# A change to a kernel

A Trainium2 kernel in raw Bass. Each change is traced through the code before it is run; then its result is given, and at the end why.

## The inputs

From the reference program:

~~~python
kernel_name = 'mk_cond_seq_d2_seqx_r8_97dd11'
~~~

The reference program's inputs, by name, type and shape:

~~~text
x: float32 [16, 128, 144]
cond_1152: float32 [16, 144]
L0_cond_W_qkv: float32 [144, 432]
L0_cond_b_qkv: float32 [432]
L0_cond_W_proj: float32 [144, 144]
L0_cond_b_proj: float32 [144]
L0_cond_W_fc1: float32 [144, 576]
L0_cond_b_fc1: float32 [576]
L0_cond_W_fc2: float32 [576, 144]
L0_cond_b_fc2: float32 [144]
L0_cond_W_ada: float32 [144, 864]
L0_cond_b_ada: float32 [864]
L1_cond_P: float32 [144, 64]
L1_cond_W: float32 [2016, 144]
L1_cond_b: float32 [2016]
~~~

## The kernel

This version passes the check below. Parts that the changes do not touch are left out, as marked.

~~~python
from contextlib import ExitStack
from math import factorial
import concourse.bass as bass
from concourse import mybir
ALU = mybir.AluOpType
ACT = mybir.ActivationFunctionType
AX = mybir.AxisListType
F32 = mybir.dt.float32
BF16 = mybir.dt.bfloat16
I32 = mybir.dt.int32
class Links:
    def __init__(self, eng, sem, apart=None):
        self.eng, self.sem, self.base, self.n, self.apart = eng, sem, 0, 0, apart
    def link(self, ins):
        self.n += 1
        ins.then_inc(self.sem, 1)
        wait(self.eng, self.sem, self.base + self.n, self.apart)
    def mark(self, ins):
        self.n += 1
        ins.then_inc(self.sem, 1)
        return self.n
    def need(self, mark):
        wait(self.eng, self.sem, self.base + mark, self.apart)
# ... lines 24 to 38 left out
def wait(eng, sem, value, apart=None):
    if isinstance(value, int) and value <= 0:
        return
    eng.wait_ge(sem, value)
    if apart is not None and not isinstance(value, int):
        eng.sem_inc(apart, 1)
def adaln_block_then_rotation(nc, x, cond, W_qkv, b_qkv, W_proj, b_proj, W_fc1, b_fc1, W_fc2, b_fc2,
                              W_ada, b_ada, P, W, bvec, gates_dram, out):
    B, L, C = x.shape
    H = 16
    D = C // H
    FF = W_fc1.shape[1]
    RD = P.shape[1]
    NSK = W.shape[0]
    EPS = 1e-6
    SCALE = float(D) ** -0.5
    C1, C2 = 128, C - 128
    K2 = C2 + 1
    SL = 32
    NC = B // 2
# ... lines 59 to 70 left out
    with ExitStack() as ctx:
        def sb(name, shape, dt=F32):
            return ctx.enter_context(nc.sbuf_tensor(name, shape, dt))
        def sem(name):
            return ctx.enter_context(nc.semaphore(name))
        banks = ctx.enter_context(nc.psum_tensor("banks", [128, 8, 512], F32))
        bank = [banks[:, i, :] for i in range(8)]
# ... lines 78 to 87 left out
        wskT1, wskT2 = sb("wskT1", [C1, NSK]), sb("wskT2", [128, NSK])
        p1, p2 = sb("p1", [C1, 2, RD]), sb("p2", [C2, 2, RD])
        ident = sb("ident", [128, 128])
# ... lines 91 to 93 left out
        upper = sb("upper", [128, RD])
        negmask = sb("negmask", [128, RD])
        zeros = sb("zeros", [128, 128])
        eye8 = sb("eye8", [128, 8, RD])
        mhalf = sb("mhalf", [128, B])
        mtwo = sb("mtwo", [128, 1])
# ... lines 100 to 105 stand in the diff
        stats = sb("stats", [128, B, 6])
        mv = sb("mv", [128, B, 2])
        rstd = sb("rstd", [128, B])
        xn = sb("xn", [128, C])
        hT1, hT2 = sb("hT1", [C1, 128]), sb("hT2", [128, 128])
        qstk = [sb(f"qstk{p}", [128, H, SL]) for p in range(2)]
        kstk = sb("kstk", [128, H, SL])
        QT, QM = sb("QT", [128, 4, 128]), sb("QM", [128, 4, 128])
        KT = [sb(f"KT{p}", [128, 4, 128]) for p in range(3)]
        V = [sb(f"V{p}", [128, H, VS]) for p in range(3)]
        E = sb("E", [128, 2, 4, 2, 128])
        Osb = sb("Osb", [128, 256])
        rsum = sb("rsum", [128, H])
# ... lines 119 to 144 left out
        A0, Bm = sb("A0", [128, NC, RD]), sb("Bm", [128, NC, RD])
        Dm = sb("Dm", [128, NC, RD])
        Xm = sb("Xm", [128, NC, RD])
        Ym = sb("Ym", [128, NC, RD])
        N1, N2, N3 = sb("N1", [128, NC, RD]), sb("N2", [128, NC, RD]), sb("N3", [128, NC, RD])
        evenL, evenH = sb("evenL", [128, NC, RD]), sb("evenH", [128, NC, RD])
        oddL, oddH = sb("oddL", [128, NC, RD]), sb("oddH", [128, NC, RD])
        rowsq = sb("rowsq", [128, NC])
        fro = sb("fro", [128, NC])
        over = sb("over", [128, NC, XSQ])
        limit, halving = sb("limit", [128, XSQ]), sb("halving", [128, XSQ])
        nsc = sb("nsc", [128, NC])
        mstep = sb("mstep", [128, NC])
        flag = sb("flag", [1, 2], I32)
        s_ldc, s_lda, s_ldb, s_ldq, s_ldp, s_ldm, s_ldP = (
# ... lines 160 to 166 stand in the diff
        k_id, k_zero, k_all, k_pad, k_fill, k_more, k_head = (
            sem(n) for n in ("k_id", "k_zero", "k_all", "k_pad", "k_fill", "k_more", "k_head"))
        s_sil, s_sTp, s_sT, s_adaP, s_mod, s_gsb, s_wTp, s_wTd1, s_wTd2, s_vP, s_v = (
            sem(n) for n in ("s_sil", "s_sTp", "s_sT", "s_adaP", "s_mod", "s_gsb", "s_wTp", "s_wTd1", "s_wTd2", "s_vP", "s_v"))
        s_LP, s_L, s_LTp, s_rsq, s_frp, s_anyp, s_flag = (
            sem(n) for n in ("s_LP", "s_L", "s_LTp", "s_rsq", "s_frp", "s_anyp", "s_flag"))
        s_Bs, s_Np, s_N, s_ev, s_od, s_high, s_Y, s_X, s_Xp, s_xsp, s_xs, s_xd, s_R, s_Bm, s_fro = (
            sem(n) for n in ("s_Bs", "s_Np", "s_N", "s_ev", "s_od", "s_high", "s_Y", "s_X", "s_Xp", "s_xsp", "s_xs", "s_xd", "s_R", "s_Bm", "s_fro"))
        s_Gp, s_Z, s_var1, s_rstd1, s_var2, s_rstd2 = (
            sem(n) for n in ("s_Gp", "s_Z", "s_var1", "s_rstd1", "s_var2", "s_rstd2"))
        (s_xn, s_xnT, s_hT, s_qkv, s_stk, s_V, s_kT, s_KT, s_qT, s_QT, s_S, s_max, s_qmT, s_qz, s_QM, s_ST, s_E, s_pv, s_O, s_Ot,
         s_on, s_OnT, s_oT, s_proj, s_pr, s_x1, s_st1) = (
            sem(n) for n in ("s_xn", "s_xnT", "s_hT", "s_qkv", "s_stk", "s_V", "s_kT", "s_KT", "s_qT", "s_QT", "s_S", "s_max",
                             "s_qmT", "s_qz", "s_QM", "s_ST", "s_E", "s_pv", "s_O", "s_Ot", "s_on", "s_OnT", "s_oT", "s_proj",
                             "s_pr", "s_x1", "s_st1"))
        s_zm, s_Grow, s_Gstep, s_root, s_Brow, s_Bstep = (
            sem(n) for n in ("s_zm", "s_Grow", "s_Gstep", "s_root", "s_Brow", "s_Bstep"))
        s_diag, s_dred, s_usc, s_ETp, s_ET, s_UTp, s_UT, s_Up, s_U, s_Mp, s_M = (
            sem(n) for n in ("s_diag", "s_dred", "s_usc", "s_ETp", "s_ET", "s_UTp", "s_UT", "s_Up", "s_U", "s_Mp", "s_M"))
        (m_xn, m_xnT, m_hT, m_h2, m_f4, m_fc1, m_gT, m_fc2, m_tmp, m_x2, m_x2r, m_x2T, m_xT, m_xT2, m_z, m_zT, m_rot, m_out, m_gb, m_x1b) = (
            sem(n) for n in ("m_xn", "m_xnT", "m_hT", "m_h2", "m_f4", "m_fc1", "m_gT", "m_fc2", "m_tmp", "m_x2", "m_x2r", "m_x2T",
# ... lines 188 to 192 left out
        s_rep, s_repP, s_mod2r = (sem(n) for n in ("s_rep", "s_repP", "s_mod2r"))
# ... lines 194 to 196 left out
            return within(b, -2, B - 3)
        def prepares(b):
            return within(b, -1, B - 2)
        def scoring(b):
            return within(b, 0, B - 1)
        def weighing(b):
# ... lines 203 to 218 stand in the diff
            return isinstance(b, int) and SQUARE <= b < SQUARE + SQ
        def scored(n):
            return banks[:, 0:4, 0:256]
        block = ctx.enter_context(nc.Block())
        @block.sync
        def _(sp):
            sp.dma_start(cond_sb[:, :], cond).then_inc(s_ldc, 16)
            for p in range(2):
                sp.dma_start(p1[:, p, :], P[0:C1, :]).then_inc(s_ldP, 16)
                sp.dma_start(p2[:, p, :], P[C1:C, :]).then_inc(s_ldP, 16)
            wv = W.rearrange("(k p) c -> p k c", p=WP)
            xv = x.rearrange("b t c -> t b c")
            def load_x(n):
                sp.dma_start(x_all[:, 4 * n:4 * n + 4, :], xv[:, 4 * n:4 * n + 4, :]).then_inc(s_ldx[n], 16)
            load_x(0)
            for n in range(4):
                sp.dma_start(wskew[:, 4 * n:4 * n + 4, :], wv[:, 4 * n:4 * n + 4, :]).then_inc(s_ldw[n], 16)
            for n in range(1, 4):
                load_x(n)
            sp.wait_ge(k_pool, 8)
            sp.dma_start(wskT2[C2:K2, :], bvec.rearrange("(a n) -> a n", a=1)).then_inc(s_ldb, 16)
            sp.dma_start(wfc1a[:, :], W_fc1[0:C1, :]).then_inc(s_ldm, 16)
            sp.wait_ge(k_pad, 2)
            sp.dma_start(wfc1b[0:C2, :], W_fc1[C1:C, 128 * FK:FF]).then_inc(s_ldm, 16)
            sp.dma_start(wfc1b[C2:K2, :], b_fc1[128 * FK:FF].rearrange("(a n) -> a n", a=1)).then_inc(s_ldm, 16)
            for k in range(FK):
                cols = slice(128 * k, 128 * k + 128)
                sp.dma_start(wfc1r[32 * k:32 * k + C2, :], W_fc1[C1:C, cols]).then_inc(s_ldm, 16)
                sp.dma_start(wfc1r[32 * k + C2:32 * k + K2, :], b_fc1[cols].rearrange("(a n) -> a n", a=1)).then_inc(s_ldm, 16)
            sp.dma_start(wfc2a[:, :, :], W_fc2[0:128 * FK, :].rearrange("(k p) n -> p k n", p=128)).then_inc(s_ldm, 16)
            sp.wait_ge(k_fill, 5)
            for n in range(2):
                sp.dma_start(wfc2b[FR * n:FR * n + FR, n, :], W_fc2[128 * FK:FF, :]).then_inc(s_ldm, 16)
            sp.dma_start(bfc2[:, :], b_fc2.rearrange("(a n) -> a n", a=1).to_broadcast([128, C])).then_inc(s_ldm, 16)
            sp.wait_ge(k_fill, 6)
            sp.dma_start(wproj1[:, :], W_proj[0:C1, :]).then_inc(s_ldp, 16)
            sp.dma_start(wproj2[0:C2, :], W_proj[C1:C, :]).then_inc(s_ldp, 16)
            sp.dma_start(wproj2[C2:K2, :], b_proj.rearrange("(a n) -> a n", a=1)).then_inc(s_ldp, 16)
            sp.wait_ge(s_gsb, 1)
            sp.dma_start(gates_dram, gates_sb[:, :]).then_inc(s_gst, 16)
            sp.wait_ge(s_gst, 16)
            gd = gates_dram.rearrange("(a b) n -> a (b n)", a=1)
            sp.dma_start(gates[:, :, :].rearrange("p b n -> p (b n)"),
                         gd.to_broadcast([128, B * 2 * C])).then_inc(s_gld, 16)
            sp.wait_ge(k_fill, 8)
# ... lines 264 to 271 stand in the diff
                             x_all[:, 2 * n:2 * n + 2, :]).then_inc(s_out, 16)
            for n in range(B // 2):
                store(n)
            sp.wait_ge(s_out, 16 * (B // 2))
        @block.gpsimd
        def _(pool):
# ... lines 278 to 295 left out
            diagonal(ident[:, :])
# ... lines 297 to 304 left out
            for t, value in ((hT2, 1.0), (qstk[0], 0.0), (qstk[1], 0.0), (kstk, 0.0), (V[0], 0.0), (V[1], 0.0), (V[2], 0.0),
                             (wskT2, 0.0)):
                nc.gpsimd.memset(t[...], value).then_inc(k_pool, 1)
            pool.wait_ge(k_pool, 7)
            nc.gpsimd.memset(kstk[:, :, D:D + 1], 1.0).then_inc(k_stack, 1)
            for p in range(3):
                nc.gpsimd.memset(V[p][:, :, VO + D:VO + D + 1], 1.0).then_inc(k_stack, 1)
# ... lines 312 to 319 left out
            def square_root(k):
                wait(pool, s_Gstep, k + 1)
                at = slice(k, k + 1)
                link(nc.gpsimd.tensor_tensor(root[:, at], rec[:, at], mhalf[:, 0:1], ALU.pow))
                nc.gpsimd.tensor_tensor(nroot2[:, at], root[:, at], mtwo[:, :], ALU.mult).then_inc(s_root, 1)
# ... lines 325 to 342 left out
            def attention(b):
                for q in range(4):
                    if q == 0 and within(b, 3, B + 1):
                        added(b - 3)
                    if STEPS.get((b, q), RD) < RD:
                        square_root(STEPS[b, q])
                        masked_column(STEPS[b, q])
# ... lines 350 to 359 left out
            for k in range(FIRST):
# ... lines 361 to 376 left out
        def _(act):
# ... lines 378 to 388 left out
            def generator_weights(n):
                act.wait_ge(s_wTp, n + 1)
                nc.scalar.activation(wskT1[:, 504 * n:504 * n + 504], bank[2 * (n % 2)][:, 0:504], ACT.Copy).then_inc(s_wTd1, 1)
# ... lines 392 to 394 left out
            def generator_entries(n):
                act.wait_ge(s_vP, n + 1)
# ... lines 397 to 408 left out
            def keys_copied(b):
                act.wait_ge(s_kT, b + 1)
                wait(act, s_ST, 2 * b - 4)
                nc.scalar.activation(KT[b % 3][:, :, :].rearrange("p j t -> p (j t)"), bank[5], ACT.Copy).then_inc(s_KT, 1)
            def queries_copied(b):
                act.wait_ge(s_qT, b + 1)
                wait(act, s_S, 2 * b)
                nc.scalar.activation(QT[:, :, :].rearrange("p j t -> p (j t)"), bank[4], ACT.Copy).then_inc(s_QT, 1)
# ... lines 417 to 420 left out
            def stacked(b):
# ... lines 422 to 424 left out
                def per_head(which):
                    return bank[4][:, C * which:C * which + C].rearrange("p (h d) -> p h d", h=H)
# ... lines 427 to 434 left out
            def attention(b):
# ... lines 436 to 439 left out
                if closing(b):
                    act.wait_ge(s_pv, 2 * b - 2)
                    wait(act, s_Ot, b - 2)
                    nc.scalar.activation(Osb[:, :], bank[6][:, 0:256], ACT.Copy).then_inc(s_O, 1)
# ... lines 444 to 453 left out
                if 0 <= b < ENTRIES:
                    generator_entries(2 * b)
                    generator_entries(2 * b + 1)
                if power(b):
                    evacuated((N1, N2, N3)[b - POWER], 5, s_Np, b - POWER + 1, s_N)
                if squaring(b):
                    evacuated(Xm, 5, s_Xp, b - SQUARE + 1, s_X)
                    evacuated(Ym, 4, s_Xp, b - SQUARE + 1, s_Y)
                if closing(b):
# ... lines 463 to 471 left out
            act.wait_ge(k_pool, 1)
            modulated(0)
            act.wait_ge(k_stack, N_STACK)
# ... lines 475 to 509 left out
        def _(dve):
# ... lines 511 to 517 left out
            fill(sT2[:, :], 1.0)
# ... lines 519 to 524 left out
            fill(A0[:, :, :], 0.0)
# ... lines 526 to 540 left out
            nc.vector.tensor_copy(sT1[:, :], bank[6][0:C1, 0:B]).then_inc(s_sT, 1)
            nc.vector.tensor_copy(sT2[0:C2, :], bank[6][0:C2, B:2 * B]).then_inc(s_sT, 1)
# ... lines 543 to 555 left out
                ins.then_inc(s_var1, 1)
            def modulations(half, src):
                dve.wait_ge(s_adaP, half + 1)
                for m, n, o in ((mod1, C1, 0), (mod2, C2, 2 * B)):
                    nc.vector.tensor_copy(m[:, 2 * half, :], src[0:n, o:o + B]).then_inc(s_mod, 1)
                    TS(m[:, 2 * half + 1, :], src[0:n, o + B:o + 2 * B], 1.0, None, ALU.add).then_inc(s_mod, 1)
# ... lines 562 to 567 stand in the diff
                nc.vector.tensor_copy(wskT2[0:C2, 504 * n:504 * n + 504],
                                      bank[1 + 2 * (n % 2)][0:C2, 0:504]).then_inc(s_wTd2, 1)
# ... lines 570 to 576 stand in the diff
                if part == 0:
                    dve.wait_ge(s_LTp, 1)
                    TT(flat(Bm), bank[5], flat(A0), ALU.subtract).then_inc(s_Bm, 1)
                if part == 1:
                    dve.wait_ge(s_Bm, 1)
                    link(TT(flat(A0), flat(Bm), flat(Bm), ALU.mult))
                if part == 2:
                    nc.vector.tensor_reduce(rowsq[:, :], A0[:, :, :], AX.X, ALU.add).then_inc(s_rsq, 1)
            eye_c = eye2[:, :].rearrange("p (a n) -> p a n", a=1).to_broadcast([128, NC, RD])
            def scaled(part):
                def each(t):
                    return t[:, :].rearrange("p (a i) -> p a i", a=1).to_broadcast([128, NC, XSQ])
                if part == 0:
                    dve.wait_ge(s_frp, 1)
                    nc.vector.tensor_copy(fro[:, :], bank[5][:, 0:NC]).then_inc(s_fro, 1)
                    dve.wait_ge(s_fro, 1)
                    link(TT(over[:, :, :], fro[:, :].rearrange("p (c a) -> p c a", a=1).to_broadcast([128, NC, XSQ]),
                            each(limit), ALU.is_gt))
                if part == 1:
                    link(TT(over[:, :, :], over[:, :, :], each(halving), ALU.mult))
                    link(nc.vector.tensor_reduce(nsc[:, :], over[:, :, :], AX.X, ALU.add))
                if part == 2:
                    link(TS(nsc[:, :], nsc[:, :], -(0.5 ** SQ), 0.5 ** SQ, ALU.mult, ALU.add))
                    TT(Bm[:, :, :], Bm[:, :, :], nsc[:, :].rearrange("p (c a) -> p c a", a=1).to_broadcast([128, NC, RD]),
                       ALU.mult).then_inc(s_Bs, 1)
# ... lines 602 to 631 left out
            def halves_joined(part):
                dve.wait_ge(s_high, 1)
                dve.wait_ge(s_od, 4)
                if part == 0:
                    STT(flat(evenL), bank[5], even(3), flat(evenL), ALU.mult, ALU.add).then_inc(s_ev, 1)
                if part == 1:
                    STT(flat(oddL), bank[4], odd(3), flat(oddL), ALU.mult, ALU.add).then_inc(s_od, 1)
            def exponential(part):
                dve.wait_ge(s_high, 2)
                dve.wait_ge(s_ev, 6)
                if part == 0:
                    TT(flat(Ym), flat(evenL), bank[5], ALU.add).then_inc(s_Y, 1)
                if part == 1:
                    TT(flat(Xm), flat(evenL), bank[5], ALU.subtract).then_inc(s_X, 1)
            def replicas(part):
# ... lines 647 to 650 left out
                nc.vector.tensor_copy(rep[:, :, 0:C2], ident[0:C2, 0:C2].rearrange("p (a n) -> p a n", a=1)
                                      .to_broadcast([C2, FK, C2])).then_inc(s_rep, 1)
                nc.vector.tensor_reduce(onerow[:, :], ident[:, C2:128:32], AX.X, ALU.add).then_inc(s_rep, 1)
                for j in range(4):
                    ins = nc.vector.tensor_reduce(group[:, j:j + 1], ident[:, 32 * j + 32 - C2:32 * j + 32], AX.X, ALU.add)
                link(ins)
            def any_over(part):
# ... lines 658 to 664 left out
                link(nc.vector.tensor_reduce(nsc[0:32, 0:1], bank[4][0:32, NC:2 * NC], AX.X, ALU.add))
                nc.vector.tensor_copy(flag[0:1, 0:1], nsc[0:1, 0:1]).then_inc(s_flag, 1)
            def more_squarings_then_R():
# ... lines 668 to 671 left out
                with dve.If(more_squarings > 0):
                    with dve.Fori(0, XSQ) as i:
# ... lines 674 to 679 left out
                        tb, kb = (t.rearrange("p (c a) -> p c a", a=1).to_broadcast([128, NC, RD]) for t in (take, keep))
                        for M, bk, T in ((Xm, 4, A0), (Ym, 5, Dm)):
                            TT(T[:, :, :], bank[bk][:, :].rearrange("p (c n) -> p c n", c=NC), tb, ALU.mult).then_inc(s_xd, 1)
                            TT(M[:, :, :], M[:, :, :], kb, ALU.mult).then_inc(s_xd, 1)
                        wait(dve, s_xd, 8 * i + 6)
                        TT(flat(Xm), flat(Xm), flat(A0), ALU.add).then_inc(s_xd, 1)
# ... lines 686 to 705 left out
            def eliminations(k):
                G, B = k < RD, k > 0
                if B:
                    j, jp = bass.ds(k - 1, 1), bass.ds(k - 1 + 2 * RD, 1)
                    bkk = bank[7][:, jp]
                    dve.wait_ge(s_Brow, k)
                if G:
                    kk = bass.ds(k, 1)
                    dve.wait_ge(s_Grow, k + 1)
                    got_rec = lk.mark(nc.vector.reciprocal(rec[:, kk], bank[7][:, kk]))
                if B:
                    wait(dve, s_zm, k)
                    got_c = lk.mark(STT(c[:, :], bkk, cG[:, j], zm[:, :], ALU.mult, ALU.subtract))
                    wait(dve, s_root, k)
                    got_sign = lk.mark(TS(cB[:, :], bkk, 0.0, nroot2[:, j], ALU.is_ge, ALU.mult))
                if G:
                    lk.need(got_rec)
                    got_cG = lk.mark(TS(cG[:, kk], Z[:, kk], rec[:, kk], negmask[:, kk], ALU.mult, ALU.mult))
                if B:
                    lk.need(got_sign)
                    got_pivot = lk.mark(STT(w[:, :], cB[:, :], root[:, j], bkk, ALU.add, ALU.subtract))
                if G:
                    lk.need(got_cG)
                    STT(Z[:, 0:2 * RD], bank[7][:, 0:2 * RD], cG[:, kk], Z[:, 0:2 * RD],
                        ALU.mult, ALU.add).then_inc(s_Gstep, 1)
                if B:
                    lk.need(got_pivot)
                    link(nc.vector.reciprocal(w[:, :], w[:, :]))
                    link(STT(cB[:, :], c[:, :], w[:, :], cG[:, j], ALU.mult, ALU.add))
                    STT(Z[:, 2 * RD:3 * RD], bank[7][:, 2 * RD:3 * RD], cB[:, :], Z[:, 2 * RD:3 * RD],
                        ALU.mult, ALU.add).then_inc(s_Bstep, 1)
            def gated(b):
                dve.wait_ge(s_proj, b + 1)
                wait(dve, s_x1, b)
                TT(tmp[:, :], bank[6][:, 256:256 + C], gates[:, b, 0:C], ALU.mult).then_inc(s_pr, 1)
            def statistics(b):
                dve.wait_ge(s_x1, b + 1)
                nc.vector.bn_stats(stats[:, b, :], x_all[:, b, :]).then_inc(s_st1, 1)
# ... lines 744 to 750 stand in the diff
            def variances(first, last):
                dve.wait_ge(s_st1, last)
                for b in range(first, last):
                    ins = nc.vector.bn_aggr(mv[:, b, :], stats[:, b, :])
                ins.then_inc(s_var2, 1)
            def transposed_E():
# ... lines 757 to 774 left out
                dve.wait_ge(s_S, 2 * b + g + 1)
                wait(dve, s_qmT, b - 1)
                nc.vector.tensor_reduce(qstk[b % 2][:, 8 * g:8 * g + 8, D:D + 1].rearrange("p (j r) a -> p r (j a)", r=4),
                                        scored(g).rearrange("p r (j m) -> p r j m", j=2),
                                        AX.X, ALU.max, negate=True).then_inc(s_max, 1)
            def attention(b):
# ... lines 781 to 788 stand in the diff
                        statistics(b - 3)
                    if q == 1 and b == B + 1:
                        modulated_rest(0)
                    if q == 1 and closing(b):
                        divided(b - 2)
                    if q == 1 and b == B + 1:
# ... lines 795 to 799 left out
                    if q == 3 and closing(b):
# ... lines 801 to 817 left out
                        variances(B - 4, B)
                        modulated_rest(3)
                    if b == POWER + 1:
                        first_power(q)
                    if b == POWER + 2:
# ... lines 823 to 832 stand in the diff
                        identities()
                    if q == 2 and b == 2:
# ... lines 835 to 848 stand in the diff
                        any_over(q - 2)
                    if q == 3 and b == 1:
                        dve.wait_ge(s_gld, 16)
            moments(0)
            modulations(0, bank[6])
            eliminations(0)
            normalized(0)
            modulations(1, bank[3])
# ... lines 857 to 869 stand in the diff
                dve.wait_ge(s_Mp, 1)
                for n in range(4):
                    nc.vector.tensor_copy(M_all[:, 2 * n:2 * n + 2, :].rearrange("p s c -> p (s c)"),
                                          bank[n][:, 0:2 * C]).then_inc(s_M, 1)
            def x2_made(b):
# ... lines 875 to 920 left out
        def _(pe):
            mm = nc.tensor.matmul
# ... lines 923 to 926 left out
            mm(bank[7][:, 0:RD], twice(p1[:, :, :]), p1[:, 0, :], start=True, stop=False)
            mm(bank[7][:, 0:RD], twice(p2[:, :, :]), p2[:, 0, :], start=False, stop=True)
            mm(bank[7][:, RD:2 * RD], twice(p1[0:RD, :, :]), ident[0:RD, 0:RD], start=True, stop=True)
            mm(bank[7][0:RD, 2 * RD:2 * RD + C1], p1[:, 0, :], ident[:, :], start=True, stop=True)
            mm(bank[7][0:RD, 2 * RD + C1:2 * RD + C], p2[:, 0, :], ident[0:C2, 0:C2], start=True, stop=True).then_inc(s_Gp, 1)
            pe.wait_ge(s_sil, 2)
            pe.transpose(bank[6][0:C1, 0:B], sil[:, 0:C1], ident[0:B, 0:B])
            pe.transpose(bank[6][0:C2, B:2 * B], sil[:, C1:C], ident[0:B, 0:B]).then_inc(s_sTp, 1)
            def generator_weights(n):
# ... lines 936 to 941 left out
                for j in range(4):
                    pe.transpose(bank[2 * (n % 2)][:, WP * j:WP * j + WP], wskew[:, 4 * n + j, 0:C1], ident[0:WP, 0:WP])
                    ins = pe.transpose(bank[1 + 2 * (n % 2)][0:C2, WP * j:WP * j + WP], wskew[:, 4 * n + j, C1:C],
                                       ident[0:WP, 0:WP])
                ins.then_inc(s_wTp, 1)
            def modulations(dst, kinds):
                pe.wait_ge(s_sT, 2)
                pe.wait_ge(s_lda, 48)
                for kind, col in enumerate(kinds):
                    for o, c0, n in ((0, 0, C1), (2 * B, C1, C2)):
                        cols = slice(col * C + c0, col * C + c0 + n)
                        to = dst[0:n, o + B * kind:o + B * kind + B]
                        mm(to, wada1[:, cols], sT1[:, :], start=True, stop=False)
                        ins = mm(to, wada2[:, cols], sT2[0:K2, :], start=False, stop=True)
                ins.then_inc(s_adaP, 1)
            def gate_rows():
                pe.wait_ge(s_mod, 8)
                for n, col in enumerate((2, 5)):
                    dst = bank[3][0:B, 128 + C * n:128 + C * n + C]
                    mm(dst, sT1[:, :], wada1[:, col * C:col * C + C], start=True, stop=False)
                    ins = mm(dst, sT2[0:K2, :], wada2[:, col * C:col * C + C], start=False, stop=True)
# ... lines 963 to 970 stand in the diff
            def product(bk, lhs, rhs):
                for c in range(NC):
                    for own, cols in both(c):
                        ins = mm(bank[bk][own, cols], lhs[own, c, :], rhs[own, c, :], start=True, stop=True)
                return ins
            def matrices_T(M, bk, done):
                for c in range(NC):
                    for own, cols in both(c):
                        ins = mm(bank[bk][own, cols], M[own, c, :], eye2[own, :], start=True, stop=True)
                ins.then_inc(done, 1)
            def powers(b):
                if b == POWER:
                    pe.wait_ge(s_Bs, 1)
                else:
                    pe.wait_ge(s_N, b - POWER)
                pe.wait_ge(s_KT, b + 2)
                product(5, *((Bm, Bm), (N1, N1), (N2, N1))[b - POWER]).then_inc(s_Np, 1)
            def high_halves(b):
# ... lines 989 to 991 left out
                pe.wait_ge(s_KT, b + 2)
                pe.wait_ge(s_QT, b + 2)
                product(4, N3, oddH)
                product(5, N3, evenH).then_inc(s_high, 1)
            def odd_part(b):
                pe.wait_ge(s_od, 5)
                pe.wait_ge(s_ev, 6)
                pe.wait_ge(s_KT, b + 2)
                product(5, Bm, oddL).then_inc(s_high, 1)
# ... lines 1001 to 1008 stand in the diff
                pe.wait_ge(s_rsq, 1)
                pe.wait_ge(s_KT, b + 2)
                mm(bank[5][:, 0:NC], halves[:, :], rowsq[:, :], start=True, stop=True).then_inc(s_frp, 1)
            def any_and_replicas(b):
                pe.wait_ge(s_Bs, 1)
                pe.wait_ge(s_QT, b + 2)
                pe.wait_ge(s_rep, 1)
                pe.wait_ge(s_mod, 4)
                mm(bank[4][:, 32:32 + 2 * B], rep[:, :, :].rearrange("p a n -> p (a n)"),
                   mod2[:, 2:4, :].rearrange("p k b -> p (k b)"), start=True, stop=True).then_inc(s_repP, 1)
                mm(bank[4][0:32, NC:2 * NC], ones[:, :], over[:, :, 0], start=True, stop=True).then_inc(s_anyp, 1)
            def generator_stage(b):
                if 0 <= b < ENTRIES:
                    pe.wait_ge(s_ldb, 16)
                    pe.wait_ge(s_KT, b + 2)
                    generator_entries(2 * b)
                    pe.wait_ge(s_QT, b + 2)
                    generator_entries(2 * b + 1)
                if b == MATRIX:
                    pe.wait_ge(s_L, 1)
                    pe.wait_ge(s_KT, b + 2)
                    matrices_T(A0, 5, s_LTp)
                if b == MATRIX + 1:
                    norms(b)
                if b == POWER:
# ... lines 1034 to 1036 left out
                if b == HALVES:
                    high_halves(b)
                if b == ODD:
# ... lines 1040 to 1042 left out
            def bank5_read(b):
                wait(pe, s_KT, min(b + 2, B))
                if 0 <= b < ENTRIES:
                    pe.wait_ge(s_v, 2 * b + 1)
                if b == MATRIX:
                    pe.wait_ge(s_Bm, 1)
                if b == MATRIX + 1:
                    pe.wait_ge(s_fro, 1)
                if power(b):
                    pe.wait_ge(s_N, b - POWER + 1)
                if b == HALVES:
                    pe.wait_ge(s_ev, 6)
                if b == ODD:
                    pe.wait_ge(s_X, 1)
                    pe.wait_ge(s_Y, 1)
                if squaring(b):
                    pe.wait_ge(s_X, b - SQUARE + 2)
            def bank4_read(b):
                wait(pe, s_QT, min(b + 2, B))
                if 0 <= b < ENTRIES:
                    pe.wait_ge(s_v, 2 * b + 2)
                if b == POWER:
                    pe.wait_ge(s_mod2r, 2)
                    pe.wait_ge(s_flag, 1)
                if b == HALVES:
                    pe.wait_ge(s_od, 5)
                if squaring(b):
                    pe.wait_ge(s_Y, b - SQUARE + 2)
            def inputs_T(b):
                pe.wait_ge(s_xn, b + 1)
                pe.transpose(bank[4][:, 0:128], xn[:, 0:C1], ident[:, :])
                pe.transpose(bank[4][0:C2, 128:256], xn[:, C1:C], ident[:, :]).then_inc(s_xnT, 1)
            def transposed_again(b):
# ... lines 1076 to 1080 left out
                pe.transpose(main_bank(b)[:, 0:128], xnq[:, b % 4, :], ident[:, :])
                pe.transpose(rest_bank(b)[:, 0:128], xrq[:, b % 4, :, :].rearrange("p a n -> p (a n)"), ident[:, :]).then_inc(m_xnT, 1)
            def qkv(b):
                pe.wait_ge(s_hT, 2 * b + 2)
                mm(bank[4][:, 0:3 * C], hT1[:, :], wqkv1[:, :], start=True, stop=False)
                mm(bank[4][:, 0:3 * C], hT2[:, :], wqkv2[:, :], start=False, stop=True).then_inc(s_qkv, 1)
            def stack_T(dst, stack, done):
                for j in range(4):
                    ins = pe.transpose(dst[:, 128 * j:128 * j + 128], stack[:, 4 * j:4 * j + 4, :].rearrange("p h s -> p (h s)"),
                                       ident[:, :])
# ... lines 1091 to 1103 left out
            def scores(b, g):
                pe.wait_ge(s_QT, b + 1)
                pe.wait_ge(s_KT, b + 1)
# ... lines 1107 to 1111 left out
                for j in range(2):
                    for r in range(4):
                        rows = slice(32 * r, 32 * r + 32)
                        ins = mm(bank[r][:, 128 * j:128 * j + 128], QT[rows, 2 * g + j, :], KT[b % 3][rows, 2 * g + j, :],
                                 start=True, stop=True)
                ins.then_inc(s_S, 1)
            def scores_T(b, g):
# ... lines 1119 to 1121 left out
                for j in range(2):
                    for r in range(4):
                        rows = slice(32 * r, 32 * r + 32)
                        ins = mm(bank[r][:, 128 * j:128 * j + 128], KT[b % 3][rows, 2 * g + j, :], QM[rows, 2 * g + j, :],
                                 start=True, stop=True)
                ins.then_inc(s_ST, 1)
            def values(b, g):
# ... lines 1129 to 1135 stand in the diff
                weights = V[b % 3][:, :, :].rearrange("p h s -> p (h s)")
                for p in range(2):
                    for i in range(4):
                        own, cols = slice(32 * i, 32 * i + 32), slice(128 * g, 128 * g + 128)
                        first = VS * (8 * g + 2 * i + p) + (0 if p else VO)
                        ins = mm(bank[6][own, cols], weights[:, first:first + 32], E[:, g, 2 * (i % 2) + p, i // 2, :],
                                 start=(p == 0), stop=(p == 1))
                ins.then_inc(s_pv, 1)
            def heads_back(b):
                pe.wait_ge(s_O, b + 1)
# ... lines 1146 to 1152 stand in the diff
                pe.transpose(bank[5][:, 0:128], ON[:, 0:C1], ident[:, :])
                pe.transpose(bank[5][0:C2, 128:256], ON[:, C1:C], ident[:, :]).then_inc(s_OnT, 1)
            def projection(b):
                pe.wait_ge(s_oT, 2 * b + 2)
# ... lines 1157 to 1169 stand in the diff
                if k > 0:
                    mm(bank[7][:, 2 * RD:3 * RD], ident[:, k - 1:k].to_broadcast([128, 128]), Z[:, 2 * RD:3 * RD],
                       start=True, stop=True).then_inc(s_Brow, 1)
            def more_squarings():
                pe.wait_ge(s_flag, 1)
                pe.wait_ge(s_X, 1 + SQ)
# ... lines 1176 to 1179 left out
                with pe.If(asked > 0):
                    pe.sem_inc(s_xs, 1)
                    with pe.Fori(0, XSQ) as i:
                        wait(pe, s_xs, i + 1, s_apart[1])
                        for c in range(NC):
                            for own, cols in both(c):
                                mm(bank[4][own, cols], Ym[own, c, :], Xm[own, c, :], start=True, stop=True)
                                ins = mm(bank[5][own, cols], Xm[own, c, :], Ym[own, c, :], start=True, stop=True)
                        ins.then_inc(s_xsp, 1)
            def U_parts(b, part):
                if part == 0:
                    pe.wait_ge(s_Bstep, RD)
                    pe.wait_ge(s_QT, B)
                    pe.transpose(bank[4][0:RD, 512 - RD:512], Z[0:RD, RD:2 * RD], ident[0:RD, 0:RD]).then_inc(s_ETp, 1)
                if part == 1:
                    pe.wait_ge(s_ET, 2)
                    mm(bank[4][:, 0:C], twice(ET[:, :, :]), PT[:, :], start=True, stop=True).then_inc(s_UTp, 1)
                if part == 2:
                    pe.wait_ge(s_UT, 2)
                    pe.transpose(bank[4][:, 0:RD], UT[0:RD, 0:C1], ident[0:RD, 0:RD])
                    pe.transpose(bank[4][:, RD:2 * RD], UTr[:, :, :].rearrange("p a n -> p (a n)"),
                                 ident[0:RD, 0:RD]).then_inc(s_Up, 1)
            def attention(b):
# ... lines 1203 to 1205 left out
                if closing(b):
# ... lines 1207 to 1213 left out
                step(b, 1, heads_back if closing(b) else None)
# ... lines 1215 to 1229 left out
                if closing(b):
# ... lines 1231 to 1237 left out
                step(b, 3, projection if closing(b) else None)
                if b == B + 1:
                    transposed_again(3)
                if scoring(b):
                    if closing(b):
# ... lines 1243 to 1255 left out
            step_rows(0)
# ... lines 1257 to 1260 left out
            step_rows(1)
            gate_rows()
            keys_T(0)
            queries_T(0)
            generator_weights(0)
            wait(pe, s_QT, 1)
# ... lines 1267 to 1275 stand in the diff
            def products():
                pe.wait_ge(s_R, 1)
                pe.wait_ge(s_pr, B)
                pe.wait_ge(m_hT, 4)
                pe.wait_ge(m_h2, 4)
                for c in range(NC):
                    for p in range(2):
                        own, half, Q = slice(64 * p, 64 * p + 64), slice(64 * (c % 2), 64 * (c % 2) + 64), c // 2
                        ins = mm(bank[2 * p + Q // 2][half, C * (Q % 2):C * (Q % 2) + C], Xm[own, c, :], UT[own, :],
                                 start=True, stop=True)
                ins.then_inc(s_Mp, 1)
            def fc1_last(Q):
# ... lines 1288 to 1290 left out
                for n in range(2):
                    mm(bank[4][FR * n:FR * n + FR, 0:256], wfc1a[:, 128 * FK:FF], hT1q[Q % 2][:, 256 * n:256 * n + 256],
                       start=True, stop=False)
                for n in range(2):
                    ins = mm(bank[4][FR * n:FR * n + FR, 0:256], wfc1b[:, :], hT2q[Q % 2][:, 256 * n:256 * n + 256],
                             start=False, stop=True)
                ins.then_inc(m_f4, 1)
            def fc1_main(Q, k):
                wait(pe, m_gT, 5 * Q - 3 + k)
                mm(bank[k][:, :], wfc1a[:, 128 * k:128 * k + 128], hT1q[Q % 2][:, :], start=True, stop=False)
            def fc1_rest(Q):
                for k in range(FK):
                    rows = slice(32 * k, 32 * k + K2)
                    ins = mm(bank[k][:, :], wfc1r[rows, :], hT2q[Q % 2][rows, :], start=False, stop=True)
                ins.then_inc(m_fc1, 1)
            def fc2(b):
                Q, cols = b // 4, slice(128 * (b % 4), 128 * (b % 4) + 128)
# ... lines 1308 to 1310 left out
                dst = bank[5 + b % 2][:, 0:C]
                for k in range(FK):
                    mm(dst, gT[Q % 2][:, k, cols], wfc2a[:, k, :], start=(k == 0), stop=False)
                n = b % 4 // 2
                mm(dst, gTl[Q % 2][:, 128 * (b % 2):128 * (b % 2) + 128], wfc2b[:, n, :], start=False, stop=True).then_inc(m_fc2, 1)
            def x2_T(Q):
# ... lines 1317 to 1321 left out
                for j in range(4):
                    pe.transpose(bank[0][:, 128 * j:128 * j + 128], x_all[:, 4 * Q + j, 0:C1], ident[:, :])
                pe.transpose(bank[1][:, 0:128], x2r[:, Q, :, :].rearrange("p a n -> p (a n)"), ident[:, :]).then_inc(m_x2T, 1)
            def projected(Q):
# ... lines 1326 to 1328 left out
                for n in range(2):
                    mm(bank[2][64 * n:64 * n + 64, 0:256], U1[:, :], xT1q[:, 256 * n:256 * n + 256], start=True, stop=False)
                for j in (0, 2, 1, 3):
                    ins = mm(bank[2][64 * (j // 2):64 * (j // 2) + 64, 128 * (j % 2):128 * (j % 2) + 128],
                             U2m[:, j, :], xT2q[:, :], start=False, stop=(j % 2 == 1))
                ins.then_inc(m_z, 1)
            def rotated(Q):
                pe.wait_ge(m_zT, Q + 1)
                wait(pe, m_out, 2 * Q)
                for j in (0, 2, 1, 3):
                    own, side = slice(64 * (j // 2), 64 * (j // 2) + 64), j % 2
                    ins = mm(bank[3 + j // 2][:, C * side:C * side + C], zq[own, 128 * side:128 * side + 128],
# ... lines 1341 to 1390 left out
    B, L, C = inputs["x"].shape
# ... lines 1392 to 1396 left out
~~~

## The check

Each version is built for the chip and then run in the instruction-level simulator with its race detector on. The run must end, and the outputs must be finite and agree with the reference within bounds. A version can fail by a data race, a semaphore race, a deadlock, NaN or inf, wrong values, a read of memory that it has not written, or a refusal by the build. The simulator fills memory that was never written with NaN and refuses most reads of bytes that still belong to an earlier tile.

## Change 1, to the kernel above

~~~diff
--- before.py
+++ after.py
@@ -100,6 +100,7 @@
         sil = sb("sil", [B, C])
         sexp = sb("sexp", [B, C])
         sT1, sT2 = sb("sT1", [C1, B]), sb("sT2", [128, B])
+        sP1, sP2 = sb("sP1", [C1, 2, NC]), sb("sP2", [128, 2, NC])
         mod1, mod2 = sb("mod1", [C1, 4, B]), sb("mod2", [C2, 4, B])
         gates_sb = sb("gates_sb", [B, 2 * C])
         gates = sb("gates", [128, B, 2 * C])
@@ -160,7 +161,7 @@
             sem(n) for n in ("s_ldc", "s_lda", "s_ldb", "s_ldq", "s_ldp", "s_ldm", "s_ldP"))
         s_ldx = [sem(f"s_ldx{n}") for n in range(4)]
         s_ldw = [sem(f"s_ldw{n}") for n in range(4)]
-        s_win, k_pool, k_stack = sem("s_win"), sem("k_pool"), sem("k_stack")
+        s_win, s_sP, k_pool, k_stack = sem("s_win"), sem("s_sP"), sem("k_pool"), sem("k_stack")
         s_gst, s_gld, s_out = sem("s_gst"), sem("s_gld"), sem("s_out")
         o_dve, o_act, o_pool = sem("o_dve"), sem("o_act"), sem("o_pool")
         s_apart = [sem(f"s_apart{i}") for i in range(2)]
@@ -203,16 +204,16 @@
             return within(b, 1, B)
         def closing(b):
             return within(b, 2, B + 1)
-        FIRST = 5
+        FIRST = 3
         STEPS = {}
         for b in range(0, B + 1):
             for q in range(4):
-                if FIRST + len(STEPS) <= RD and (q < 3 or b % 4 < 3):
+                if FIRST + len(STEPS) <= RD and (q < 3 or b % 5 < 4):
                     STEPS[b, q] = FIRST + len(STEPS)
         assert FIRST + len(STEPS) == RD + 1 and max(STEPS) <= (B, 0)
         def only(b, step):
             return isinstance(b, int) and b == step
-        ENTRIES, MATRIX, POWER, HALVES, ODD, SQUARE = 2, 4, 6, 9, 10, 11
+        ENTRIES, MATRIX, POWER, HALVES, ODD, SQUARE = 2, 5, 7, 10, 11, 12
         def power(b):
             return isinstance(b, int) and POWER <= b < POWER + 3
         def squaring(b):
@@ -264,8 +265,7 @@
             for i in range(RD - 1):
                 at = (RD - 1) * i - i * (i - 1) // 2 - i
                 sp.wait_ge(s_v, min(4, (at + RD - 2) // 504 + 1))
-                for p in range(2):
-                    sp.dma_start(A0[64 * p + i:64 * p + i + 1, :, :], v[p:B:2, at:at + RD]).then_inc(s_win, 16)
+                sp.dma_start(A0[i:i + RD + 1:RD, :, :], v[:, at:at + RD]).then_inc(s_win, 16)
             def store(n):
                 sp.wait_ge(m_out, n + 1)
                 sp.dma_start(out[2 * n:2 * n + 2, :, :].rearrange("b t c -> t b c"),
@@ -562,6 +562,10 @@
             def gates_copied():
                 dve.wait_ge(s_adaP, 3)
                 nc.vector.tensor_copy(gates_sb[:, :], bank[3][0:B, 128:128 + 2 * C]).then_inc(s_gsb, 1)
+            def conditions_by_parity():
+                dve.wait_ge(s_sT, 2)
+                for to, t in ((sP1, sT1), (sP2, sT2)):
+                    nc.vector.tensor_copy(to[:, :, :], t[:, :].rearrange("k (c p) -> k p c", p=2)).then_inc(s_sP, 1)
             def generator_weights(n):
                 dve.wait_ge(s_wTp, n + 1)
                 dve.wait_ge(k_pool, 8)
@@ -570,7 +574,7 @@
             def identities():
                 link(nc.vector.tensor_copy(eye8[:, :, :], eye2[:, :].rearrange("p (a n) -> p a n", a=1).to_broadcast([128, 8, RD])))
             def triangles():
-                dve.wait_ge(s_win, 32 * (RD - 1))
+                dve.wait_ge(s_win, 16 * (RD - 1))
                 TT(A0[:, :, :], A0[:, :, :], upper[:, :].rearrange("p (a n) -> p a n", a=1).to_broadcast([128, NC, RD]),
                    ALU.mult).then_inc(s_L, 1)
             def generator(part):
@@ -744,7 +748,7 @@
             def divided(b):
                 dve.wait_ge(s_Ot, b + 1)
                 wait(dve, s_OnT, b)
-                slots = bank[6][:, 256:512].rearrange("p (h s) -> p h s", h=H)
+                slots = bank[7][:, 256:512].rearrange("p (h s) -> p h s", h=H)
                 link(nc.vector.reciprocal(rsum[:, :].rearrange("p (h a) -> p h a", a=1), slots[:, :, D:D + 1]))
                 TT(ON[:, :].rearrange("p (h d) -> p h d", h=H), slots[:, :, 0:D],
                    rsum[:, :].rearrange("p (h a) -> p h a", a=1).to_broadcast([128, H, D]), ALU.mult).then_inc(s_on, 1)
@@ -781,8 +785,15 @@
                 for q in range(4):
                     if scoring(b) and q % 2 == 0:
                         maximum(b, q // 2)
+                    if q == 2 and b == MATRIX:
+                        generator(0)
+                    if q == 2 and b == MATRIX + 1:
+                        scaled(0)
+                    if q == 2 and b == HALVES:
+                        halves_joined(0)
                     if q == 2 and b == ODD:
                         exponential(0)
+                        exponential(1)
                     if (b, q) in STEPS:
                         eliminations(STEPS[b, q])
                     if q == 1 and within(b, 3, B + 1):
@@ -823,10 +834,8 @@
                         second_power(q)
                     if q == 0 and b == HALVES:
                         third_power()
-                    if q >= 2 and b == HALVES:
-                        halves_joined(q - 2)
-                    if q == 2 and b == ODD:
-                        exponential(1)
+                    if q == 3 and b == HALVES:
+                        halves_joined(1)
                     if q == 1 and 0 <= b < 3:
                         moments(b + 1)
                     if q == 3 and b == 1:
@@ -835,14 +844,14 @@
                         replicas(0)
                     if q == 3 and b == 2:
                         replicas(1)
-                    if q == 3 and b == 3:
+                    if q == 3 and b == MATRIX - 1:
                         triangles()
-                    if q >= 2 and b == MATRIX:
-                        generator(q - 2)
+                    if q == 3 and b == MATRIX:
+                        generator(1)
                     if q == 0 and b == MATRIX + 1:
                         generator(2)
-                    if q >= 2 and b == MATRIX + 1:
-                        scaled(q - 2)
+                    if q == 3 and b == MATRIX + 1:
+                        scaled(1)
                     if q == 0 and b == POWER:
                         scaled(2)
                     if q >= 2 and b == POWER:
@@ -857,13 +866,12 @@
             eliminations(1)
             gates_copied()
             normalized(1)
+            conditions_by_parity()
             generator_weights(0)
             generator_weights(1)
             eliminations(2)
             generator_weights(2)
-            eliminations(3)
             generator_weights(3)
-            eliminations(4)
             for b in range(0, B + 2):
                 attention(b)
             def products_evacuated():
@@ -963,8 +971,9 @@
                 ins.then_inc(s_adaP, 1)
             def generator_entries(n):
                 dst = bank[5 - n % 2][0:B, 0:504]
-                mm(dst, sT1[:, :], wskT1[:, 504 * n:504 * n + 504], start=True, stop=False)
-                mm(dst, sT2[:, :], wskT2[:, 504 * n:504 * n + 504], start=False, stop=True).then_inc(s_vP, 1)
+                pe.wait_ge(s_sP, 2)
+                mm(dst, sP1[:, :, :].rearrange("k p c -> k (p c)"), wskT1[:, 504 * n:504 * n + 504], start=True, stop=False)
+                mm(dst, sP2[:, :, :].rearrange("k p c -> k (p c)"), wskT2[:, 504 * n:504 * n + 504], start=False, stop=True).then_inc(s_vP, 1)
             def both(c):
                 for p in range(2):
                     yield slice(64 * p, 64 * p + 64), slice(RD * c, RD * c + RD)
@@ -1001,8 +1010,8 @@
             def squared(b):
                 pe.wait_ge(s_X, b - SQUARE + 1)
                 pe.wait_ge(s_Y, b - SQUARE + 1)
-                pe.wait_ge(s_KT, b + 2)
-                pe.wait_ge(s_QT, b + 2)
+                pe.wait_ge(s_KT, min(b + 2, B))
+                pe.wait_ge(s_QT, min(b + 2, B))
                 product(5, Ym, Xm)
                 product(4, Xm, Ym).then_inc(s_Xp, 1)
             def norms(b):
@@ -1129,7 +1138,6 @@
                 pe.wait_ge(s_E, 2 * b + g + 1)
                 if g == 0:
                     wait(pe, s_O, b)
-                    wait(pe, s_on, b)
                     pe.wait_ge(s_V, b + 1)
                 else:
                     wait(pe, s_pr, b)
@@ -1146,7 +1154,7 @@
                 wait(pe, s_pr, b)
                 for n in range(2):
                     cols = slice(128 * n, 128 * n + 128)
-                    ins = pe.transpose(bank[6][:, 256 + 128 * n:384 + 128 * n], Osb[:, cols], ident[:, :])
+                    ins = pe.transpose(bank[7][:, 256 + 128 * n:384 + 128 * n], Osb[:, cols], ident[:, :])
                 ins.then_inc(s_Ot, 1)
             def normalized_T(b):
                 pe.wait_ge(s_on, b + 1)
@@ -1157,13 +1165,20 @@
                 mm(bank[6][:, 256:256 + C], oT1[:, :], wproj1[:, :], start=True, stop=False)
                 mm(bank[6][:, 256:256 + C], oT2[:, :], wproj2[:, :], start=False, stop=True).then_inc(s_proj, 1)
             def step(b, q, before=None):
+                if before == heads_back:
+                    rows_read(max([-1] + [n for at, n in STEPS.items() if at < (b, q)]) + 1)
+                    before(b - 2)
                 if (b, q) in STEPS:
+                    if closing(b) and q > 1:
+                        pe.wait_ge(s_on, b - 1)
                     step_rows(STEPS[b, q])
-                if before:
+                if before == projection:
                     before(b - 2)
-            def step_rows(k):
+            def rows_read(k):
                 wait(pe, s_Gstep, min(k, RD))
                 wait(pe, s_Bstep, k - 1)
+            def step_rows(k):
+                rows_read(k)
                 if k < RD:
                     mm(bank[7][:, 0:2 * RD], ident[:, k:k + 1].to_broadcast([128, 128]), Z[:, 0:2 * RD],
                        start=True, stop=True).then_inc(s_Grow, 1)
@@ -1267,9 +1282,7 @@
             inputs_T(1)
             step_rows(2)
             generator_weights(1)
-            step_rows(3)
             generator_weights(2)
-            step_rows(4)
             generator_weights(3)
             for b in range(0, B + 2):
                 attention(b)
~~~

### Trace

Step 1. Inventory, in diff order.
- New SBUF `sP1` [C1,2,NC] and `sP2` [128,2,NC]; new semaphore `s_sP`.
- `FIRST` 5→3, and `b % 4 < 3` becomes `b % 5 < 4`. MATRIX, POWER, HALVES, ODD and SQUARE each go up by one.
- Window DMA: one per row instead of two, into `A0[i:i+RD+1:RD]`.
- `conditions_by_parity` added on DVE.
- `triangles` waits 16*(RD-1).
- `divided` reads bank 7 [256:512] instead of bank 6.
- DVE order: `generator(0)`, `scaled(0)`, `halves_joined(0)` and both `exponential` parts stand before `eliminations` at q=2.
- Prologue: `eliminations(3)`/`(4)` and `step_rows(3)`/`(4)` removed.
- `generator_entries` uses sP1/sP2 after `s_sP` 2.
- `squared` takes min(b+2, B).
- `values` loses `wait(pe, s_on, b)`.
- `heads_back` writes bank 7 and runs before `step_rows`; `rows_read` split out; `s_on` wait added for q>1.

Step 2. Sizes. `both` uses 64-row halves, so RD=64. Four groups of 504 give 2016 = 64*63/2. x_all loads as 4×4, so B=16 and NC=8. The reused 32-row blocks with K2=C2+1, and C a multiple of H=16, give C=144, C2=16, D=9. The two new tensors cost 64 bytes per partition each, which is small.

Step 3. Does STEPS still meet its assert? It needs steps 3..64, which is 62. Each five b's give 19. b=0..14 gives 57 (steps 3..59), b=15 (15%5=0) gives four (60..63), and (16,0) gets 64. So 3+62=65=RD+1 and max is (16,0) ≤ (B,0). The assert holds. The prologue runs 0, 1, 2 on DVE and PE, and step 3 falls on (0,0). Pool uses `range(FIRST)` and the same dictionary. `eliminations(64)` needs `s_root` 64, from `square_root(63)` at (15,3), which is earlier.

Step 4. Parity layout. `t.rearrange("k (c p) -> k p c", p=2)` sends batch 2c+p to slot p*8+c. The matmul then puts batch 2c+p on partition p*8+c of the entries, hence of `v`. The old DMA placed `v[p:B:2]`, batch 2c+p, at partition 64p+i, block c. The new destination has partitions i and i+64 (i=62: slice 62:127:64 gives 62 and 126), then c, then 64 columns. The source goes row by row over 16 rows, p outer. The element order agrees, 1024 elements each.

Is the access legal? The destination steps 64 partitions in dim 0 only; the source's partitions are also dim 0. The DMA warning in the Trainium skill's "DMA: Bandwidth & Descriptors" concerns later dims stepping partitions, and as written neither side does that. The shapes are [2,8,64] against [16,64]; the old pair was [1,8,64] against [8,64], so ranks already differed and dims were not matched one to one.

Step 5. Counts. There are 63 DMAs at 16, total 1008, equal to `16 * (RD - 1)`. All must finish before the full total is reached, so partial completions cannot satisfy it. Each DMA waits on `s_v` as before: i=0 needs 1; i=62 has at=1953, (1953+62)//504+1=4. The columns read are unchanged.

Step 6. Who writes sP before it is read? The two copies wait for `s_sT` 2. Rows 16..127 of sT2 come from `fill(sT2[:, :], 1.0)`, issued before the copies that raise `s_sT`. The old entries matmul read all 128 rows of sT2 on that same chain. Both sP copies cover their whole tensors, each adds 1, and PE waits for 2.

Step 7. Bank 7 against the elimination's reads. Could `heads_back` write while DVE reads rows in bank 7? At (2,1) the last earlier step is (2,0): b=0 holds 3..6, b=1 holds 7..10, so (2,0)=11. `rows_read(12)` waits for Gstep 12 and Bstep 11. `eliminations(11)` raises Gstep to 12 after reading 0:128, and Bstep to 11 as its final bank-7 read, behind the `lk` waits. At b=16 and 17 it is `rows_read(65)`, Gstep 64 and Bstep 64. The writes are held back.

Step 8. `step_rows` at (b,1) follows `heads_back` at once, with no wait on `s_on`. Can it write bank 7 while `divided` reads? On DVE `eliminations(STEPS[b,1])` precedes `divided(b-2)` at q=1, and it waits for `s_Brow` k and `s_Grow` k+1. Both row matmuls are therefore complete before `divided` begins. The next bank-7 write, at q=2, waits `s_on` b-1, which is the count after `divided(b-2)`. At b=4, q=3 is absent but q=2 already waited, so (5,0) is covered. At b=16 no step has q>1; the next write is `heads_back(15)` at b=17. `normalized_T(14)` waits `s_on` 15 and feeds `projection(14)` at (16,3), so PE has waited by then.

Step 9. Does that order close a cycle? PE at (b,2) waits for `divided(b-2)`, which needs `s_Ot` b-1 from the already issued `heads_back`. `heads_back` needs elimination (b,0), whose rows PE issued at (b,0). DVE's `maximum(b,0)` stands before that elimination, but the old `step_rows` at (b,1) needed the same Gstep, so scores(b,0) already precede. At (16,1), where no step exists, no scoring stands in the way either.

Step 10. Bank 6 after the wait's removal. `values(b-1,0)` waits `s_O` b-1, so the Osb copy has finished. What of `gated(b-3)`, which reads bank 6 [256:400]? Formerly `values(b-1,0)` needed `s_on` b-1, which needed `heads_back(b-2)`, so in PE order it stands behind `heads_back(b-2)`. That keeps `wait(pe, s_pr, b)`, here s_pr ≥ b-2, so gated(b-3) is over. `values(b-1,1)` keeps its own `s_pr` b-1. The dropped wait protected only the read that has moved.

Step 11. Moved DVE work. `generator(0)` at (5,2) waits `s_LTp`, from the PE stage at b=5; `scaled(0)` at (6,2) and `halves_joined(0)` at (10,2) wait similarly. `exponential(0)` already stood before the elimination at q=2 and waited on a PE stage of its own b, so that stage is reachable without elimination (b,2). `triangles` at (4,3) precedes MATRIX=5. `rsq` comes at (6,0) for `norms` at b=6. Powers run at 7,8,9, third power at (10,0), and both exponential parts at 11 give s_X 1 and s_Y 1 for `squared(12)`.

Step 12. Late squarings. The old unclamped wait b+2 ≤ 16 with SQUARE=11 fits SQ=4, so they now run at 12..15. b=15 would ask for 17; the min makes it 16. `bank5_read(15)` asks for s_X 5, and ACT gives it at b=15. Bank 4 is then reused by `U_parts`, whose first part prints only `s_Bstep` RD and `s_QT` B, while ACT's Ym copy of b=15 is one stage nearer. The call places of `U_parts` and `more_squarings` are left out. s_Bstep 64 now comes at (16,0), after (15,3), so the part stands at b≥16.

Step 13. `main_bank`/`rest_bank` are left out. `products` writes banks 0 to 3 after `m_hT` 4 and `m_h2` 4, which suggests the first four re-transposes live there, away from bank 7.

Step 14. Weighing. No printed line yields a fault. The riskiest new access is the transpose into bank 7 beside elimination and `divided` reads; it is closed by `rows_read(...)` before it, the `s_Brow`/`s_Grow` waits on DVE, and `pe.wait_ge(s_on, b - 1)` for q>1. The remaining risk is an unseen bank-4 order at b=16, which would be a race. The forecast is a pass.

Verdict before the run: it passes the check (chance of passing: 76 in 100).

### Result

The version passed the check.

## Why change 1 passed

A near version deadlocked:

~~~text
DeadlockException: Deadlock detected!
simulate(): machine quiescent with 21 timeline(s) still parked — deadlock:
  core 0 I-1371: parked on SemWait { wait: SyncWait { sync_type: semaphore, id: 159, ant_name: Some("s_Xp"), wait_mode: sem_ge_imm, wait_value: Some(4), wait_reg: None }, receive_overhead_ns: 8 }
  core 0 I-220: parked on SemWait { wait: SyncWait { sync_type: semaphore, id: 233, ant_name: Some("m_out"), wait_mode: sem_ge_imm, wait_value: Some(1), wait_reg: None }, receive_overhead_ns: 0 }
[cut]
~~~

From that version to this one (the hunks that bear on the fault; 5 others are left out):

~~~diff
--- before.py
+++ after.py
@@ -1004,6 +1011,6 @@
                 pe.wait_ge(s_X, b - SQUARE + 1)
                 pe.wait_ge(s_Y, b - SQUARE + 1)
-                pe.wait_ge(s_KT, b + 2)
-                pe.wait_ge(s_QT, b + 2)
+                pe.wait_ge(s_KT, min(b + 2, B))
+                pe.wait_ge(s_QT, min(b + 2, B))
                 product(5, Ym, Xm)
                 product(4, Xm, Ym).then_inc(s_Xp, 1)
~~~

Moving `SQUARE` from 11 to 12 puts the squarings at b=12 to 15. `squared(b)` used to wait for `s_KT` and `s_QT` at b+2. At b=15 that is 17, but `keys_copied` and `queries_copied` raise those semaphores once per batch, so 16 is the most they reach. `pe.wait_ge(s_KT, min(b + 2, B))` and its `s_QT` twin ask for 16.

The near version keeps the bare `b + 2`. PE therefore stops in `squared(15)` before `product(4, Xm, Ym).then_inc(s_Xp, 1)`. The message shows a waiter parked on `s_Xp` at 4, which is 15 - 12 + 1 in ACT's `evacuated(Xm, 5, s_Xp, b - SQUARE + 1, s_X)`. The stores stay parked on `m_out` at 1. PE's own parked line is cut, so that link is likely, and the counts support it.

The rule comes from the code: a wait must not exceed the total of the increments. In the kernel before the change, `SQUARE` at 11 made the last value 16.

The five left-out hunks are not printed; that they are the parity copies and their uses, with the window DMA already reading `v[:, at:at+RD]` in row order, is inferred. `conditions_by_parity` puts batch 2c+p on row 8p+c to match. Without it, wrong values are likely, but the deadlock hides them (not run).

The trace in hindsight. The forecast was right. Step 12 decided it: "b=15 would ask for 17; the min makes it 16" is the near version's deadlock, and step 4 closes the parity order. The counts recheck: 3+62=65, 63 windows give 1008, (2,0) holds step 11, and at i=62 the offset is 1953. Step 12 inferred SQ=4, and the parked `s_Xp` value of 4 agrees. Step 12 on `U_parts`, step 13 on `main_bank`, and step 10 on where `values` is called rest on left-out lines. The pass shows that no race was reported on those buffers in the simulator; it proves nothing about the chip.

To carry over. When a pipeline stage is moved later, recompute every wait whose value grows with the stage index at its last trip, and compare it with the total number of increments. When per-parity DMAs are merged into one, check that the producer's row order matches the destination's.
